# Buffering and load schedule of the residual tiles, with the depth of the weight ring, in a two-level Strassen–Winograd FFN kernel

A Trainium2 kernel in Tile, reviewed for correctness before it was run.

## The reference

~~~python
import numpy as np
import jax
import jax.numpy as jnp
def _softmax(x, axis=-1):
    return jax.nn.softmax(x, axis=axis)
def _gelu(x):
    return jax.nn.gelu(x, approximate=True)
def _silu(x):
    return jax.nn.silu(x)
def _sigmoid(x):
    return jax.nn.sigmoid(x)
def _layernorm(x, axis=-1, eps=1e-05):
    m = jnp.mean(x, axis=axis, keepdims=True)
    v = jnp.var(x, axis=axis, keepdims=True)
    return (x - m) / jnp.sqrt(v + eps)
def _scatter_add(tgt, idx, src, axis=0):
    return tgt.at[idx].add(src)
def _segment_sum(src, seg, n):
    return jax.ops.segment_sum(src, seg, n)
kernel_name = 'mk_adaln_ffn_d1_seqx_r4_e95f4a'
def setup_inputs(seed: int=0):
    np.random.seed(seed)
    _w = jnp.asarray
    def _rec_inputs():
        import jax
        import jax.numpy as jnp
        _rk = jax.random.key(seed)
        x = -7.109e-05 + 0.9999 * jax.random.normal(jax.random.fold_in(_rk, 1), (64, 64, 1024), jnp.float32)
        _lenS = 64 - jax.random.randint(jax.random.fold_in(_rk, 7), (64,), 0, max(1, 64 // 4) + 1, jnp.int32)
        _lenS2 = 64 - jax.random.randint(jax.random.fold_in(_rk, 8), (64,), 0, max(1, 64 // 4) + 1, jnp.int32)
        itok_B_0_15 = jax.random.randint(jax.random.fold_in(_rk, 11), (64,), 0, 16, jnp.int32)
        return (x, itok_B_0_15)
    x, itok_B_0_15 = _rec_inputs()
    def _L0_cond_setup():
        import jax, jax.numpy as jnp
        import numpy as np
        B, C, T = (64, 64, 1024)
        S, D = (16, 64)
        key = jax.random.key(seed)
        k1, k2, k3 = jax.random.split(key, 3)
        x = jax.random.normal(k1, (B, C, T), dtype=jnp.float32)
        condition = jax.random.randint(k2, (B,), 0, S, dtype=jnp.int64)
        bound = float(np.sqrt(6.0 / C))
        weights = jax.random.uniform(k3, (S, C, D), dtype=jnp.float32, minval=-bound, maxval=bound)
        return {'x': x, 'condition': condition, 'weights': weights}
    _L0_cond_all = _L0_cond_setup()
    _L0_cond_in = {k: v for k, v in _L0_cond_all.items() if k in ('weights',)}
    del _L0_cond_all
    def _L0_ffn_setup():
        import jax, jax.numpy as jnp
        import numpy as np
        BATCH, SEQ, D = (2, 512, 1024)
        K, TOPK, RANK = (64, 16, 16)
        ALPHA = 32.0
        SCALING = ALPHA / RANK
        key = jax.random.key(seed)
        k1, k2, k3, k4 = jax.random.split(key, 4)
        x = jax.random.normal(k1, (BATCH, SEQ, D), dtype=jnp.float32)
        A = jax.random.normal(k2, (K, RANK, D), dtype=jnp.float32) * 0.02
        B = jax.random.normal(k3, (K, D, RANK), dtype=jnp.float32) * 0.02
        Wr = jax.random.normal(k4, (K, D), dtype=jnp.float32) * 0.02
        return {'x': x, 'A': A, 'B': B, 'Wr': Wr}
    _L0_ffn_all = _L0_ffn_setup()
    _L0_ffn_in = {k: v for k, v in _L0_ffn_all.items() if k in ('A', 'B', 'Wr')}
    del _L0_ffn_all
    return {'x': x, 'itok_B_0_15': itok_B_0_15, 'L0_cond_weights': _L0_cond_in['weights'], 'L0_ffn_A': _L0_ffn_in['A'], 'L0_ffn_B': _L0_ffn_in['B'], 'L0_ffn_Wr': _L0_ffn_in['Wr']}
def reference(x, itok_B_0_15, L0_cond_weights, L0_ffn_A, L0_ffn_B, L0_ffn_Wr):
    import jax
    import jax.numpy as jnp
    def _L0_cond_ref(x, condition, weights):
        import jax, jax.numpy as jnp
        import numpy as np
        B, C, T = (64, 64, 1024)
        S, D = (16, 64)
        W = weights[condition]
        return jnp.einsum('bct,bcd->bdt', x, W)
    def _L0_ffn_ref(x, A, B, Wr):
        import jax, jax.numpy as jnp
        import numpy as np
        BATCH, SEQ, D = (2, 512, 1024)
        K, TOPK, RANK = (64, 16, 16)
        ALPHA = 32.0
        SCALING = ALPHA / RANK
        prefix = x.shape[:-1]
        xf = x.reshape(-1, x.shape[-1])
        N = xf.shape[0]
        scores = xf @ Wr.T
        top_vals, top_idx = jax.lax.top_k(scores, TOPK)
        gates = jax.nn.softmax(top_vals, axis=-1)
        G = jnp.zeros((N, K), xf.dtype).at[jnp.arange(N)[:, None], top_idx].set(gates)
        h = jnp.einsum('nd,krd->nkr', xf, A)
        out = jnp.einsum('nkr,kdr->nd', h * G[:, :, None], B)
        return (out * SCALING).reshape(*prefix, -1)
    x = x + _L0_ffn_ref(_L0_cond_ref(x, itok_B_0_15, L0_cond_weights), L0_ffn_A, L0_ffn_B, L0_ffn_Wr)
    return x
_drawn_inputs = setup_inputs
def setup_inputs(seed=0):
    import zlib
    import numpy as np
    out = dict(_drawn_inputs(seed))
    spreads = {}
    factors = {}
    for name, (base, spread) in spreads.items():
        noise = np.random.default_rng([zlib.crc32(name.encode()), seed]).standard_normal(out[name].shape)
        drawn = base * np.exp(spread * noise) if base else spread * noise
        out[name] = jnp.asarray(drawn.astype(out[name].dtype))
    for name, factor in factors.items():
        out[name] = (out[name] * factor).astype(out[name].dtype)
    return out
~~~

## The kernel before

This version deadlocked:

~~~text
DeadlockException: Deadlock detected!
Tile o_7_00_6614 (needed by I-6615, InstDMACopy from kernel.py::542) is waiting for a slot of tag 'o' of pool 'rp' (bufs=3); all of that tag's slots are held by o_6_00_6235, o_6_10_6237, o_6_11_6239.
If the tiles on a line above must be live at the same time, raise bufs= for their tag or give some of them another tag.
  line 808, in kernel: with tile.TileContext(nc) as tc:
~~~

~~~python
from contextlib import ExitStack
import concourse.bass as bass
import concourse.tile as tile
from concourse import mybir
from concourse.bass import ds, ts
from concourse.masks import make_identity
from concourse._compat import with_exitstack
F32 = mybir.dt.float32
I32 = mybir.dt.int32
AF = mybir.ActivationFunctionType
ALU = mybir.AluOpType
PSUM = bass.MemoryType.PSUM
P = 128
BANK = 512
TOPK = 16
SCALING = 2.0
TAKEN = -3.0e38
TPG = 4
CH = 4
HN = TPG * P // 2
HALF = BANK // 2
RING = 13
KC = 16
@with_exitstack
def kernel_body(
    ctx: ExitStack,
    tc: tile.TileContext,
    x: bass.AP,
    x_t: bass.AP,
    cond: bass.AP,
    cw: bass.AP,
    a_t: bass.AP,
    b_t: bass.AP,
    wr_t: bass.AP,
    out: bass.AP,
):
    nc = tc.nc
    N, T = x.shape
    B = cond.shape[1]
    C, D = N // B, cw.shape[1]
    KR = b_t.shape[0] * b_t.shape[3] * b_t.shape[2]
    K = wr_t.shape[1]
    NT = N // P
    NG = NT // TPG
    HT = T // 2
    assert 2 * C == P and C == D and KR == T and HT == BANK == CH * P and TOPK == 16
    assert 2 * K == P and NT % TPG == 0
    const = ctx.enter_context(tc.tile_pool(name="const", bufs=1))
    blocks = ctx.enter_context(tc.tile_pool(name="blocks", bufs=1))
    extra = ctx.enter_context(tc.tile_pool(name="extra", bufs=3))
    xp = ctx.enter_context(tc.tile_pool(name="xp", bufs=1))
    small = ctx.enter_context(tc.tile_pool(name="small", bufs=2))
    rp = ctx.enter_context(tc.tile_pool(name="rp", bufs=3))
    acc = ctx.enter_context(tc.tile_pool(name="acc", bufs=8, space=PSUM))
    ctx.enter_context(tc.manual_schedule())
    apool = ctx.enter_context(tc.tile_pool(name="apool", bufs=1, side="right"))
    first_group = ctx.enter_context(ExitStack())
    bpool = first_group.enter_context(tc.tile_pool(name="bpool", bufs=1, side="right"))
    mp0 = first_group.enter_context(tc.tile_pool(name="mp0", bufs=5, side="right"))
    bsum = first_group.enter_context(tc.tile_pool(name="bsum", bufs=4, side="right"))
    def add(o, a, b):
        nc.vector.tensor_tensor(o, a, b, ALU.add)
    def sub(o, a, b):
        nc.vector.tensor_tensor(o, a, b, ALU.subtract)
    xq = {}
    def load_x(g: int, i: int, j: int, queue=nc.sync):
        t = xq[g, i, j] = xp.tile([P, CH, HN], F32, tag=f"x{i}{j}", name=f"x_{g}_{i}{j}")
        queue.dma_start(t, x_t[g, i, j])
    def load_block(name, src, r, c, pool, parts=1):
        t = pool.tile(src.shape[2:], F32, name=name)
        for k in range(parts):
            s = ts(k, CH // parts)
            nc.sync.dma_start(t[:, s, :], src[r, c][:, s, :])
        return t
    cond_b = const.tile([P, B], I32)
    load_x(0, 0, 0, nc.scalar)
    a11 = load_block("a11", a_t, 0, 0, apool, 2)
    nc.scalar.dma_start(cond_b, cond.to_broadcast([P, B]))
    load_x(0, 1, 0)
    a21 = load_block("a21", a_t, 1, 0, apool)
    load_x(0, 0, 1)
    load_x(0, 1, 1)
    a12 = load_block("a12", a_t, 0, 1, apool)
    wr_sb = bpool.tile([P, 2 * CH, K], F32, name="wr_sb")
    nc.sync.dma_start(wr_sb, wr_t.rearrange("(c p) k -> p c k", p=P))
    a22 = load_block("a22", a_t, 1, 1, apool)
    b12 = load_block("b12", b_t, 0, 1, bpool)
    b22 = load_block("b22", b_t, 1, 1, bpool)
    b11 = load_block("b11", b_t, 0, 0, bpool)
    b21 = load_block("b21", b_t, 1, 0, bpool)
    row_i = const.tile([P, 1], I32)
    nc.gpsimd.iota(row_i, [[0, 1]], base=0, channel_multiplier=1)
    row = const.tile([P, 1], F32)
    nc.vector.tensor_copy(row[:C], row_i[:C])
    nc.vector.tensor_scalar(row[C:], row_i[C:], float(C), None, ALU.subtract)
    idx = const.tile([P, NT], I32)
    for j in range(2):
        h = slice(j * C, (j + 1) * C)
        nc.vector.tensor_scalar(
            idx[h],
            cond_b[h].rearrange("p (n j) -> p n j", j=2)[:, :, j],
            float(C),
            row[h],
            ALU.mult,
            ALU.add,
        )
    ident = const.tile([P, P], F32)
    make_identity(nc, ident)
    idle = acc.tile([P, P], F32, tag="acc", name="idle")
    for _ in range(10):
        nc.tensor.matmul(idle, lhsT=ident, rhs=ident, start=True, stop=True)
    two_i = bpool.tile([P, K], F32, name="two_i")
    nc.vector.tensor_tensor(two_i, ident[:, 0:K], ident[:, K:P], ALU.add)
    ws = {}
    def gather(g: int):
        w_st = small.tile([P, TPG, D], F32, tag="w_st", name=f"w_st_{g}")
        for i in range(TPG):
            n = g * TPG + i
            nc.gpsimd.indirect_dma_start(
                out=w_st[:, i, :],
                out_offset=None,
                in_=cw,
                in_offset=bass.IndirectOffsetOnAxis(ap=idx[:, n : n + 1], axis=0),
            )
        ws[g] = w_st
    gather(0)
    hb = {
        (i, j): blocks.tile([P, CH, HN], F32, name=f"hb{i}{j}") for i in range(2) for j in range(2)
    }
    gg = blocks.tile([P, TPG * P], F32, name="gg")
    def scores_t(st):
        g = st["g"]
        s = acc.tile([P, 2, HN], F32, tag="acc", name=f"st_{g}")
        for h in range(2):
            for c in range(2 * CH):
                e = slice((c % 2) * K, (c % 2 + 1) * K)
                nc.tensor.matmul(
                    s[e, h, :],
                    lhsT=wr_sb[:, c, :],
                    rhs=xq[g, c // CH, h][:, c % CH, :],
                    start=(h == 0 and c < 2),
                    stop=(c >= 2 * CH - 2),
                    skip_group_check=True,
                )
        st_sb = bpool.tile([P, 2 * HN], F32, tag="st_sb", name=f"st_sb_{g}")
        nc.scalar.copy(st_sb, s.rearrange("p h n -> p (h n)"))
        st["st"] = st_sb
    def turn(st):
        g = st["g"]
        sp = acc.tile([P, TPG, K], F32, tag="acc", name=f"sp_{g}")
        for i in range(TPG):
            nc.tensor.matmul(
                sp[:, i, :], lhsT=st["st"][:, ts(i, P)], rhs=two_i, start=True, stop=True
            )
        zr = bpool.tile([P, TPG, K], F32, tag="zr", name=f"zr_{g}")
        nc.scalar.copy(zr, sp)
        st["zr"] = zr
    def scores(st):
        g = st["g"]
        sw = acc.tile([P, TPG, K], F32, tag="acc", name=f"sw_{g}")
        for i in range(TPG):
            for j in range(2):
                r = slice(j * C, (j + 1) * C)
                if "zr" in st:
                    nc.tensor.matmul(
                        sw[r, i, :],
                        lhsT=ws[g][r, i, :],
                        rhs=st["zr"][r, i, :],
                        start=True,
                        stop=True,
                    )
                    continue
                for k in range(2):
                    nc.tensor.matmul(
                        sw[r, i, ts(k, K // 2)].rearrange("p (d k) -> p d k", d=2),
                        lhsT=ws[g][r, i, :],
                        rhs=halves(st["z"][i // 2, k])[r, i % 2, :, HALF:],
                        start=True,
                        stop=True,
                    )
        scs = small.tile([P, TPG, K], F32, tag="sc", name=f"sc_{g}", bufs=1)
        nc.scalar.copy(scs, sw)
        st["sc"] = scs
    def route_top(st):
        g, scs = st["g"], st["sc"]
        top = small.tile([P, TPG, 16], F32, tag="tops", name=f"tops_{g}", bufs=1)
        neg = small.tile([P, TPG], F32, tag="negs", name=f"negs_{g}", bufs=1)
        e = small.tile([P, TPG, K], F32, tag="es", name=f"es_{g}", bufs=1)
        total = small.tile([P, TPG], F32, tag="totals", name=f"totals_{g}", bufs=1)
        inv = small.tile([P, TPG], F32, tag="invs", name=f"invs_{g}", bufs=1)
        for i in range(TPG):
            nc.vector.max(top[:, i, 0:8], scs[:, i, :])
        nc.vector.tensor_scalar(neg, top[:, :, 0], -1.0, None, ALU.mult)
        st.update(top=top, neg=neg, e=e, total=total, inv=inv)
    def exps(st, *tiles):
        for i in tiles:
            nc.scalar.activation(
                st["e"][:, i, :],
                st["sc"][:, i, :],
                AF.Exp,
                bias=st["neg"][:, i : i + 1],
                scale=1.0,
            )
    def rest(st, *tiles):
        g, top, e, total, inv = (st[k] for k in ("g", "top", "e", "total", "inv"))
        for i in tiles:
            left = small.tile([P, K], F32, tag="left", name=f"left_{g}_{i}", bufs=1)
            left2 = small.tile([P, K], F32, tag="left2", name=f"left2_{g}_{i}", bufs=1)
            nc.vector.match_replace(
                out=left,
                in_to_replace=top[:, i, 0:8],
                in_values=st["sc"][:, i, :],
                imm_value=TAKEN,
            )
            nc.vector.max(top[:, i, 8:16], left)
            nc.vector.match_replace(
                out=left2, in_to_replace=top[:, i, 8:16], in_values=left, imm_value=TAKEN
            )
            nc.vector.scalar_tensor_tensor(
                e[:, i, :],
                left2,
                TAKEN,
                e[:, i, :],
                ALU.is_le,
                ALU.mult,
                accum_out=total[:, i : i + 1],
            )
            if i + 1 == TPG:
                nc.vector.reciprocal(inv, total)
                nc.vector.tensor_scalar(inv, inv, SCALING, None, ALU.mult)
    def scaled(st):
        st["g2"] = []
        for i in range(TPG):
            g2 = small.tile([P, 2, K], F32, tag=f"g2_{i}", name=f"g2_{st['g']}_{i}", bufs=1)
            nc.scalar.activation(
                g2,
                st["e"][:, i, :].unsqueeze(1).to_broadcast([P, 2, K]),
                AF.Copy,
                scale=st["inv"][:, i : i + 1],
            )
            st["g2"].append(g2)
    def gates(st):
        gp = acc.tile([P, TPG, P], F32, tag="acc", name=f"gp_{st['g']}")
        for i in range(TPG):
            nc.tensor.transpose(gp[:, i, :], st["g2"][i].rearrange("p a k -> p (a k)"), ident)
        nc.scalar.copy(gg.rearrange("p (i n) -> p i n", n=P), gp)
    def halves(m):
        return m.rearrange("p s (d k) -> p s d k", d=2)
    def gated(st, i, j):
        g, z = st["g"], st["z"].pop((i, j))
        zp = [acc.tile([P, CH, 2, D], F32, tag="acc", name=f"zp_{g}_{i}{j}_{b}") for b in range(2)]
        for c in range(CH):
            for s in range(2):
                for b in range(2):
                    r = slice(b * C, (b + 1) * C)
                    for e in range(2):
                        nc.tensor.matmul(
                            zp[b][e * D : (e + 1) * D, c, s, :],
                            lhsT=halves(z)[r, s, c // 2, ds(c % 2 * P + e * D, D)],
                            rhs=ws[g][r, 2 * i + s, :],
                            start=True,
                            stop=True,
                        )
        def tokens(t):
            return t.rearrange("p c (s b d) -> p c s b d", s=2, b=2)
        g_ij = tokens(gg[:, ts(i, HN)].unsqueeze(1).to_broadcast([P, CH, HN]))
        for b in range(2):
            nc.vector.tensor_tensor(
                tokens(hb[j, i])[:, :, :, b, :], zp[b], g_ij[:, :, :, b, :], ALU.mult
            )
    def left_sums(l):
        l11, l12, l21, l22 = l[0, 0], l[1, 0], l[0, 1], l[1, 1]
        ops = {"p1": l11, "p2": l12, "p4": l22}
        def tile_of(p):
            ops[p] = extra.tile([P, CH, HN], F32, tag="ex", name=f"sum_{p}")
            return ops[p]
        def s3():
            sub(l21, l11, l21)
            ops["p7"] = l21
        def s2():
            sub(tile_of("p6"), l22, ops["p7"])
        def s1():
            add(tile_of("p5"), ops["p6"], l11)
        def s4():
            sub(tile_of("p3"), l12, ops["p6"])
        def s1_s2():
            add(tile_of("p5"), l21, l22)
            sub(tile_of("p6"), ops["p5"], l11)
        return ops, {"s1": s1, "s2": s2, "s3": s3, "s4": s4, "s1_s2": s1_s2}
    LEAVES = ("p1", "p2", "p3", "p6", "p4", "p7", "p5")
    STAY = ("p1", "p2", "p3", "p5")
    RAW = ("p1", "p2", "p3")
    ORDER = {
        "h": ("p1", "p2", "p4", "p6", "p7", "p5", "p3"),
        "o": ("p1", "p7", "p4", "p6", "p5", "p2", "p3"),
    }
    FIRST = {
        "h": ("p1", "p2", "p5", "p6", "p7", "p4", "p3"),
        "o": ("p1", "p7", "p6", "p2", "p5", "p4", "p3"),
    }
    WIDTH = {"h": HALF + KC, "o": HALF}
    def quads(t, w):
        return [[t[:, 2 * i : 2 * i + 2, ts(j, w)] for j in range(2)] for i in range(2)]
    leaf_d = {}
    for k in "ho":
        for j in ORDER[k]:
            for p in LEAVES:
                if k == "o" or p not in STAY:
                    leaf_d[k, j, p] = tc.dram_tile([P, 2, WIDTH[k]], F32, name=f"{k}_{j}_{p}")
    for j, (r, c) in {"p1": (0, 0), "p2": (1, 0), "p3": (1, 1)}.items():
        (q11, _), (q21, q22) = quads(b_t[r, c], HALF)
        leaf_d.update({("o", j, "p1"): q11, ("o", j, "p2"): q21, ("o", j, "p3"): q22})
    def leaf_steps(k, j, block, pool):
        (q11, q12), (q21, q22) = quads(block, WIDTH[k])
        made = {}
        def staged(name):
            t = pool.tile([P, 2 * (HALF + KC)], F32, tag="leaf", name=name)
            return t[:, : 2 * WIDTH[k]].rearrange("p (c k) -> p c k", c=2)
        def raw():
            for t, p in ((q11, "p1"), (q21, "p2"), (q22, "p3")):
                nc.sync.dma_start(leaf_d[k, j, p], t)
        def step(op_, p, a, b):
            def f():
                made[p] = staged(f"{k}s_{j}_{p}")
                op_(made[p], *(made[v] if isinstance(v, str) else v for v in (a, b)))
                nc.sync.dma_start(leaf_d[k, j, p], made[p])
            return f
        if k == "o":
            steps = [
                step(sub, "p5", q12, q11),
                step(sub, "p6", q22, "p5"),
                step(sub, "p4", q21, "p6"),
                step(sub, "p7", q22, q12),
            ]
            return steps if j in RAW else [raw] + steps
        stay.update({(k, j, "p1"): q11, (k, j, "p2"): q21, (k, j, "p3"): q22, (k, j, "p5"): q12})
        return [
            step(sub, "p7", q22, q12),
            lambda: sub(q12, q12, q11),
            step(sub, "p6", q22, q12),
            step(sub, "p4", q21, "p6"),
        ]
    parents, to_fetch, ring, stay = [], [], [], {}
    def order_of_use():
        for n in range(len(parents) + 1):
            for p in LEAVES:
                m = n - 1 if p in ("p3", "p4") else n
                if 0 <= m < len(parents):
                    par = parents[m]
                    if par["level"] == 2 and (par["kind"] == "o" or p not in STAY):
                        to_fetch.append((par["kind"], par["j"], p))
    def fetch():
        if to_fetch:
            key = to_fetch.pop(0)
            t = pools["bp"].tile([P, 2 * (HALF + KC)], F32, tag="b", name="l{}_{}_{}".format(*key))
            t = t[:, : 2 * WIDTH[key[0]]].rearrange("p (c k) -> p c k", c=2)
            nc.sync.dma_start(t, leaf_d[key])
            ring.append((key, t))
    def weights(k, j, p):
        if (k, j, p) in stay:
            return stay[k, j, p]
        key, t = ring.pop(0)
        assert key == (k, j, p)
        return t
    pools = {"mp": mp0}
    def parent(kind, st, j, level, left, whole, done):
        g = st["g"]
        par = {"kind": kind, "g": g, "j": j, "level": level, "done": done}
        width = WIDTH[kind] if g > 1 else HALF
        def begin():
            name = f"m_{g}_{kind}_{j}"
            if g and kind == "h":
                m = pools["zp"].tile([P, 2, 2 * (HALF + KC)], F32, tag="z", name=name)
            else:
                m = pools["mp"].tile([P, 2, BANK], F32, tag="m", name=name)
            v = halves(m)[:, :, :, :width]
            par.update(m=m, v=v, q=[[v[:, i, k, :] for k in range(2)] for i in range(2)])
            par.update(bank={}, val={}, width=width)
        def whole_w(c):
            w = whole[j][:, c, :]
            return w.rearrange("p (d k) -> p d k", d=2)[:, :, :HALF] if kind == "h" else w
        def half(s):
            par["bank"][s] = acc.tile([P, BANK], F32, tag="acc", name=f"{kind}_{g}_{j}_{s}")
            for c in range(CH):
                piece(s, c)
            copy_out(s)
        def copy_out(s):
            b = par["bank"][s].rearrange("p (d k) -> p d k", d=2)
            nc.scalar.copy(par["v"][:, s, :, :], b)
        def piece(s, c):
            nc.tensor.matmul(
                par["bank"][s],
                lhsT=left()[j][:, c, ts(s, P)],
                rhs=whole_w(c),
                start=c == 0,
                stop=c == CH - 1,
                skip_group_check=True,
            )
        def both():
            for s in range(2):
                par["bank"][s] = acc.tile([P, BANK], F32, tag="acc", name=f"{kind}_{g}_{j}_{s}")
            for c in range(CH):
                for s in range(2):
                    piece(s, c)
            for s in range(2):
                copy_out(s)
        def prepare():
            lp = pools["lp"]
            t1, t2, t3, t4 = (
                lp.tile([P, 2, P], F32, tag=n, name=f"l_{n}", bufs=1 if n == "t2" else 2)
                for n in ("t1", "t2", "t3", "t4")
            )
            (l11, l21), (l12, l22) = quads(left()[j], P)
            add(t1, l21, l22)
            sub(t2, t1, l11)
            sub(t3, l11, l21)
            sub(t4, l12, t2)
            par["leaf"] = dict(p1=l11, p2=l12, p3=t4, p4=l22, p5=t1, p6=t2, p7=t3)
        def mm(bank, p, first):
            w, v = weights(kind, j, p), par["leaf"][p]
            for c in range(2):
                nc.tensor.matmul(
                    bank,
                    lhsT=v[:, c, :],
                    rhs=w[:, c, :width],
                    start=first and c == 0,
                    stop=c == 1,
                    skip_group_check=True,
                )
            if (kind, j, p) not in stay:
                fetch()
        par.update(begin=begin, half=half, both=both, prepare=prepare, mm=mm)
        return par
    def run(par, before, after, hooks):
        two = par and par["level"] == 2
        tail = before and before["level"] == 2
        def bank(n):
            par["bank"][n] = acc.tile(
                [P, par["width"]],
                F32,
                tag="acc",
                name=f"{par['kind']}_{par['g']}_{par['j']}_{n}",
            )
            return par["bank"][n]
        def copied(n):
            lt = pools["lt"].tile(
                [P, HALF + KC], F32, tag=n, name=f"l_{n}", bufs=2 if n == "a" else 1
            )
            par["val"][n] = lt[:, : par["width"]]
            nc.scalar.copy(par["val"][n], par["bank"]["x"])
        def part(pr, i, j, n, v):
            add(pr["q"][i][j], pr["bank"][n], pr["val"][v])
        def third():
            before["mm"](before["bank"]["x"], "p3", False)
            nc.scalar.copy(before["q"][0][1], before["bank"]["x"])
        def fourth():
            before["mm"](before["bank"]["w"], "p4", False)
            part(before, 1, 0, "w", "a")
        if par:
            par["begin"]()
        if two:
            par["mm"](bank("x"), "p1", True)
            copied("r1")
            par["mm"](bank("y"), "p2", True)
            part(par, 0, 0, "y", "r1")
        elif par and hooks["both"]:
            par["both"]()
        elif par:
            par["half"](0)
        if tail:
            third()
        if two:
            par["mm"](par["bank"]["x"], "p6", False)
            copied("a")
        if tail:
            fourth()
        for f in hooks["mid"]:
            f()
        if after and after["level"] == 2:
            after["prepare"]()
        for f in hooks["late"]:
            f()
        if two:
            par["mm"](bank("w"), "p7", True)
            par["mm"](par["bank"]["x"], "p5", False)
            copied("b")
            part(par, 1, 1, "w", "b")
        elif par and not hooks["both"]:
            par["half"](1)
        if before:
            before["done"](before["m"], before["v"])
        for f in hooks["end"]:
            f()
    def finish(par, st):
        o, q = st["os"][0, 1], par["q"]
        for s, k, v in ((0, 0, q[0][0]), (1, 1, q[1][1]), (0, 1, par["val"]["b"]), (1, 0, par["val"]["a"])):
            add(o[:, s, ts(k, HALF)], o[:, s, ts(k, HALF)], v)
        z = acc.tile([P, HALF], F32, tag="acc", name="last_z")
        for s, k, p, b, queue in ((0, 1, "p3", z, nc.sync), (1, 0, "p4", par["bank"]["w"], nc.scalar)):
            par["mm"](b, p, p == "p3")
            add(o[:, s, ts(k, HALF)], b, o[:, s, ts(k, HALF)])
            queue.dma_start(out[ts(st["g"] * TPG + s, P), ts(1, BANK)], o[:, s, :])
    def z_parents(st, order, levels, whole):
        st["z"] = {}
        held, m_, v_ = set(), {}, {}
        def acc_to(a, b):
            add(v_[a], v_[a], v_[b])
        def done(j):
            def f(m, v):
                m_[j], v_[j] = m, v
                held.add(j)
                if j == "p2":
                    acc_to("p2", "p1")
                    st["z"][0, 0] = m
                elif j == "p6":
                    acc_to("p1", "p6")
                elif j == "p3":
                    acc_to("p1", "p3")
                    st["z"][0, 1] = m_["p1"]
                if j == "p7":
                    assert "p6" in held
                    acc_to("p7", "p1")
                if {"p7", "p4"} <= held and (1, 0) not in held:
                    held.add((1, 0))
                    acc_to("p4", "p7")
                    st["z"][1, 0] = m_["p4"]
                if {"p7", "p4", "p5"} <= held and (1, 1) not in held:
                    held.add((1, 1))
                    acc_to("p7", "p5")
                    st["z"][1, 1] = m_["p7"]
                    acc_to("p1", "p5")
            return f
        return [
            parent("h", st, j, n, lambda: st["x_ops"], whole, done(j))
            for j, n in zip(order, levels)
        ]
    def load_res(st, *quarters):
        g = st["g"]
        st.setdefault("os", {})
        for i, j in quarters:
            o = st["os"][i, j] = rp.tile([P, 2, BANK], F32, tag="o", name=f"o_{g}_{i}{j}")
            nc.sync.dma_start(
                o,
                x[ds((g * TPG + 2 * i) * P, 2 * P), ts(j, BANK)].rearrange("(s p) t -> p s t", p=P),
            )
    def o_parents(st, order, levels, whole):
        g = st["g"]
        m_ = {}
        def into(i, j, t, last=False):
            o = st["os"][i, j]
            add(o, o, t)
            if last:
                nc.sync.dma_start(
                    out[ds((g * TPG + 2 * i) * P, 2 * P), ts(j, BANK)].rearrange(
                        "(s p) t -> p s t", p=P
                    ),
                    o,
                )
        def late():
            if {"p2", "p5", "p4"} <= m_.keys():
                into(0, 1, m_["p5"])
        def done(j):
            def f(m, v):
                m_[j] = m
                if j == "p1":
                    into(0, 0, m)
                elif j == "p2":
                    into(0, 0, m, True)
                    late()
                elif j == "p6":
                    add(m_["p1"], m_["p1"], m)
                    into(1, 0, m_["p1"], {"p7", "p4"} <= m_.keys())
                elif j == "p4":
                    into(1, 0, m, {"p7", "p6"} <= m_.keys())
                    late()
                elif j == "p7":
                    into(1, 1, m)
                    into(1, 0, m, {"p4", "p6"} <= m_.keys())
                elif j == "p5":
                    assert {"p6", "p7"} <= m_.keys()
                    add(m, m, m_["p1"])
                    into(1, 1, m, True)
                    late()
                else:
                    into(0, 1, m, True)
            return f
        return [
            parent("o", st, j, n, lambda: st["h_ops"], whole, done(j))
            for j, n in zip(order, levels)
        ]
    at2 = apool.tile([P, CH, 2 * (HALF + KC)], F32, name="at2")
    at3 = apool.tile([P, CH, 2 * (HALF + KC)], F32, name="at3")
    at4 = apool.tile([P, CH, 2 * (HALF + KC)], F32, name="at4")
    ar = {"p1": a11, "p2": a21, "p3": a22, "p4": at4, "p5": a12, "p6": at2, "p7": at3}
    bt2 = bpool.tile([P, CH, BANK], F32, name="bt2")
    bt3 = bpool.tile([P, CH, BANK], F32, name="bt3")
    br = {"p1": b11, "p2": b21, "p3": b22, "p4": b21, "p5": b12, "p6": bt2, "p7": bt3}
    sts = [{"g": g} for g in range(NG)]
    for k, g in (
        [("h", 0), ("o", 0), ("h", 1)]
        + [(k, n) for g in range(2, NG) for k, n in (("h", g), ("o", g - 1))]
        + [("o", NG - 1)]
    ):
        st = sts[g]
        order = (ORDER if g else FIRST)[k]
        st[k] = len(parents)
        if k == "h":
            lv = {0: (1,) * 7, 1: (1, 1, 2, 2, 2, 2, 2)}.get(g, (2,) * 7)
            parents += z_parents(st, order, lv, ar)
        else:
            parents += o_parents(st, order, (2,) * 7 if g else (1,) * 7, br)
    order_of_use()
    hooks = [{"mid": [], "late": [], "end": [], "both": False} for _ in parents + [None]]
    hooks[0]["both"] = True
    def at(n, when, f, *args):
        hooks[n][when].append(lambda: f(*args))
    def x_operands(st):
        l = {(i, j): xq[st["g"], i, j] for i in range(2) for j in range(2)}
        st["x_ops"], st["x_sums"] = left_sums(l)
    def h_operands(st):
        st["h_ops"], st["h_sums"] = left_sums(hb)
    def sums(st, which, *steps):
        for s in steps:
            st[which][s]()
    def a_sums(which):
        t1, t2, t3, t4 = a12, at2, at3, at4
        if which == 1:
            sub(t1, a12, a11)
        elif which == 2:
            sub(t2, a22, t1)
        elif which == 3:
            sub(t3, t2, a11)
        else:
            sub(t4, a21, t2)
    def b_sums(which):
        if which == 1:
            sub(b12, b12, b11)
        elif which == 2:
            sub(bt2, b22, b12)
        elif which == 3:
            sub(bt3, bt2, b11)
        else:
            sub(b21, b21, bt2)
    def steps_of(lst, n):
        for _ in range(n):
            if lst:
                lst.pop(0)()
    b_steps = [
        f for j in ("p2", "p1", "p3", "p5", "p6", "p7", "p4") for f in leaf_steps("o", j, br[j], bsum)
    ]
    a_steps = [f for j in ("p5", "p6", "p7", "p4", "p3") for f in leaf_steps("h", j, ar[j], bsum)]
    late_steps = []
    def a_leaf(j):
        late_steps.extend(leaf_steps("h", j, ar[j], pools["al"]))
    def second_level():
        first_group.close()
        for n, b in (("bp", RING), ("lp", 2), ("lt", 2), ("zp", 6), ("mp", 3), ("al", 2)):
            pools[n] = ctx.enter_context(tc.tile_pool(name=n, bufs=b, reuse_waits="tile"))
    def fetches(n):
        for _ in range(n):
            fetch()
    st, nxt = sts[0], sts[1]
    h, o = st["h"], st["o"]
    x_operands(st)
    a_sums(1)
    sums(st, "x_sums", "s1_s2")
    a_sums(2)
    at(h + 1, "mid", a_sums, 3)
    at(h + 1, "end", scores_t, st)
    at(h + 1, "end", sums, st, "x_sums", "s3")
    at(h + 2, "mid", turn, st)
    at(h + 2, "mid", a_sums, 4)
    at(h + 2, "end", scores, st)
    at(h + 3, "mid", route_top, st)
    at(h + 3, "mid", sums, st, "x_sums", "s4")
    at(h + 3, "end", exps, st, 0, 1, 2, 3)
    at(h + 4, "mid", rest, st, 0, 1, 2, 3)
    at(h + 4, "end", scaled, st)
    at(h + 4, "end", b_sums, 1)
    at(h + 5, "mid", gates, st)
    at(h + 5, "mid", gated, st, 0, 0)
    at(h + 5, "end", b_sums, 2)
    at(h + 6, "mid", b_sums, 3)
    at(h + 6, "end", h_operands, st)
    at(o, "mid", gated, st, 1, 0)
    at(o, "mid", sums, st, "h_sums", "s3")
    at(o, "end", gated, st, 1, 1)
    at(o, "end", sums, st, "h_sums", "s2")
    at(o + 1, "mid", gated, st, 0, 1)
    at(o + 2, "mid", sums, st, "h_sums", "s1")
    at(o + 3, "mid", sums, st, "h_sums", "s4")
    at(o + 4, "mid", b_sums, 4)
    for k, n in ((h + 4, 2), (h + 5, 5), (h + 6, 1), (o + 1, 4), (o + 3, 4), (o + 5, 4)):
        at(k, "end", steps_of, a_steps, n)
    for k, n in ((h + 6, 4), (o, 1), (o + 1, 3), (o + 2, 6), (o + 3, 3), (o + 4, 5), (o + 5, 2)):
        at(k, "end", steps_of, b_steps, n)
    at(o + 6, "mid", steps_of, b_steps, 5)
    at(o + 6, "end", steps_of, b_steps, 99)
    at(h + 1, "mid", gather, 1)
    for i, j in ((0, 0), (1, 0), (0, 1), (1, 1)):
        at(o, "end", load_x, 1, i, j)
    at(o + 2, "mid", x_operands, nxt)
    at(o + 2, "mid", scores_t, nxt)
    at(o + 3, "mid", turn, nxt)
    at(o + 3, "end", sums, nxt, "x_sums", "s3")
    at(o + 4, "mid", scores, nxt)
    at(o + 4, "end", route_top, nxt)
    at(o + 5, "mid", exps, nxt, 0, 1)
    at(o + 5, "end", exps, nxt, 2, 3)
    at(o + 6, "late", rest, nxt, 0)
    st = nxt
    h, o = st["h"], st["o"]
    at(h + 0, "mid", fetches, 5)
    at(h + 0, "end", fetches, 5)
    at(h + 1, "mid", fetches, RING - 10)
    for n in range(3):
        at(h + n, "late", rest, st, n + 1)
    at(h + 3, "mid", scaled, st)
    at(h + 3, "end", gates, st)
    at(h + 6, "mid", gated, st, 0, 0)
    at(h + 6, "mid", gated, st, 1, 0)
    at(h + 8, "mid", gated, st, 1, 1)
    at(h + 8, "mid", gated, st, 0, 1)
    at(h + 2, "end", a_leaf, "p1")
    at(h + 3, "mid", a_leaf, "p2")
    for n in range(8):
        at(h + 3 + n // 2, ("late", "end")[n % 2], steps_of, late_steps, 1)
    for st in sts[2:]:
        n = st["h"] + 7
        last = st["g"] + 1 == NG
        at(n + 1, "mid", scores, st)
        at(n + 1, "late", route_top, st)
        at(n + 2, "mid", exps, st, 0, 1)
        at(n + 2, "end", exps, st, 2, 3)
        for i in range(TPG):
            at(n + (3 + i // 2 if last else 4 + i), ("late", "end")[last and i % 2], rest, st, i)
        at(n + (5 if last else 8), "mid", scaled, st)
        at(n + (5 if last else 8), "late", gates, st)
        m = n + (5 if last else 8)
        at(m, "end", gated, st, 0, 0)
        at(m, "end", gated, st, 1, 0)
        m = n + (7 if last else 9)
        at(m, "mid", gated, st, 1, 1)
        at(m, "mid", gated, st, 0, 1)
    for st in sts:
        g, h, o = st["g"], st["h"], st["o"]
        if not g:
            at(h + 2, "mid", load_res, st, (0, 0), (1, 0), (1, 1))
        else:
            if g > 1:
                at(h - 1, "mid", x_operands, st)
                at(h + 1, "mid" if g == 2 else "late", sums, st, "x_sums", "s3")
            at(h + 1, "end", sums, st, "x_sums", "s2")
            at(h + 2, "end", sums, st, "x_sums", "s1")
            at(h + 3, "end", sums, st, "x_sums", "s4")
            at(o - 2, "end", h_operands, st)
            at(o - 1, "end", sums, st, "h_sums", "s3")
            at(o + 0, "end", sums, st, "h_sums", "s2")
            at(o + 1, "end", sums, st, "h_sums", "s1")
            at(o + 2, "end", sums, st, "h_sums", "s4")
            at(o - 4, "mid", load_res, st, (0, 0), (1, 0), (1, 1))
            if g + 1 < NG:
                at(h + 3, "mid", gather, g + 1)
                at(h + 3, "end", load_x, g + 1, 0, 0)
                at(h + 4, "end", load_x, g + 1, 1, 0)
                at(h + 5, "mid", load_x, g + 1, 1, 1)
                at(h + 6, "mid", load_x, g + 1, 0, 1)
        at(o + 5, "mid", load_res, st, (0, 1))
    for n, par in enumerate(parents):
        if n == sts[1]["h"]:
            second_level()
        after = parents[n + 1] if n + 1 < len(parents) else None
        run(par, parents[n - 1] if n else None, after, hooks[n])
    finish(parents[-1], sts[-1])
_OUT = (64, 64, 1024)
def kernel(x, itok_B_0_15, L0_cond_weights, L0_ffn_A, L0_ffn_B, L0_ffn_Wr):
    import numpy as np
    import concourse.bacc as bacc
    from concourse.bass_utils import run_bass_kernel_spmd
    B, C, T = x.shape
    K, R, _ = L0_ffn_A.shape
    rows = np.asarray(x).reshape(B * C, T)
    def in_blocks(*ts_):
        parts = [t.reshape(2, CH, P, 2, 2, -1).transpose(0, 3, 2, 1, 4, 5) for t in ts_]
        return np.concatenate(parts, -1).reshape(2, 2, P, CH, -1)
    laid = {
        "x": rows,
        "x_t": rows.reshape(-1, 2, HN, 2, CH, P).transpose(0, 3, 1, 5, 4, 2),
        "cond": np.asarray(itok_B_0_15).reshape(1, B),
        "cw": np.asarray(L0_cond_weights).reshape(-1, L0_cond_weights.shape[2]),
        "a_t": in_blocks(
            np.asarray(L0_ffn_A).transpose(2, 1, 0).reshape(T, R * K), np.asarray(L0_ffn_Wr).T
        ),
        "b_t": in_blocks(np.asarray(L0_ffn_B).transpose(2, 0, 1).reshape(R * K, T)),
        "wr_t": np.asarray(L0_ffn_Wr).T,
    }
    nc = bacc.Bacc("TRN2", target_bir_lowering=False, num_devices=1)
    arrays, args = {}, []
    for name, a in laid.items():
        a = np.ascontiguousarray(a)
        arrays[f"in_{name}_dram"] = a
        args.append(
            nc.dram_tensor(
                f"in_{name}_dram", a.shape, mybir.dt.from_np(a.dtype), kind="ExternalInput"
            ).ap()
        )
    out = nc.dram_tensor("out_dram", (B * C, T), F32, kind="ExternalOutput").ap()
    with tile.TileContext(nc) as tc:
        kernel_body(tc, *args, out)
    r = run_bass_kernel_spmd(nc, [arrays], core_ids=[0])
    return r.results[0]["out_dram"].reshape(_OUT)
~~~

## The change

The four residual quarters of a token group each get their own slot in `rp`, so a whole group can be loaded ahead of its output products. For the last group, whose output products directly follow those of the group before, the four loads are spread over four consecutive parents, in the order in which the earlier group stores its quarters. The weight ring gives up one slot to pay for part of the extra SBUF.

~~~diff
--- before.py
+++ after.py
@@ -18,9 +18,9 @@
 TPG = 4
 CH = 4
 HN = TPG * P // 2
 HALF = BANK // 2
-RING = 13
+RING = 12
 KC = 16
 @with_exitstack
 def kernel_body(
     ctx: ExitStack,
@@ -49,9 +49,9 @@
     blocks = ctx.enter_context(tc.tile_pool(name="blocks", bufs=1))
     extra = ctx.enter_context(tc.tile_pool(name="extra", bufs=3))
     xp = ctx.enter_context(tc.tile_pool(name="xp", bufs=1))
     small = ctx.enter_context(tc.tile_pool(name="small", bufs=2))
-    rp = ctx.enter_context(tc.tile_pool(name="rp", bufs=3))
+    rp = ctx.enter_context(tc.tile_pool(name="rp", bufs=4))
     acc = ctx.enter_context(tc.tile_pool(name="acc", bufs=8, space=PSUM))
     ctx.enter_context(tc.manual_schedule())
     apool = ctx.enter_context(tc.tile_pool(name="apool", bufs=1, side="right"))
     first_group = ctx.enter_context(ExitStack())
@@ -741,12 +741,13 @@
         at(m, "end", gated, st, 1, 0)
         m = n + (7 if last else 9)
         at(m, "mid", gated, st, 1, 1)
         at(m, "mid", gated, st, 0, 1)
+    QUARTERS = ((1, 0), (1, 1), (0, 0), (0, 1))
     for st in sts:
         g, h, o = st["g"], st["h"], st["o"]
         if not g:
-            at(h + 2, "mid", load_res, st, (0, 0), (1, 0), (1, 1))
+            at(h + 2, "mid", load_res, st, *QUARTERS)
         else:
             if g > 1:
                 at(h - 1, "mid", x_operands, st)
                 at(h + 1, "mid" if g == 2 else "late", sums, st, "x_sums", "s3")
@@ -757,16 +758,16 @@
             at(o - 1, "end", sums, st, "h_sums", "s3")
             at(o + 0, "end", sums, st, "h_sums", "s2")
             at(o + 1, "end", sums, st, "h_sums", "s1")
             at(o + 2, "end", sums, st, "h_sums", "s4")
-            at(o - 4, "mid", load_res, st, (0, 0), (1, 0), (1, 1))
+            for k, q in enumerate(QUARTERS):
+                at(o - 2 + k if g + 1 == NG else o - 4, "mid", load_res, st, q)
             if g + 1 < NG:
                 at(h + 3, "mid", gather, g + 1)
                 at(h + 3, "end", load_x, g + 1, 0, 0)
                 at(h + 4, "end", load_x, g + 1, 1, 0)
                 at(h + 5, "mid", load_x, g + 1, 1, 1)
                 at(h + 6, "mid", load_x, g + 1, 0, 1)
-        at(o + 5, "mid", load_res, st, (0, 1))
     for n, par in enumerate(parents):
         if n == sts[1]["h"]:
             second_level()
         after = parents[n + 1] if n + 1 < len(parents) else None
~~~

## The check

The check is the build for the chip, then a run in the instruction-level simulator with its race detector on. The run must end, and the outputs must be finite and agree with the reference within bounds. The ways it can end:

A. it passes
B. a data race: two accesses to the same memory (SBUF, PSUM or DRAM) that nothing orders, a PSUM bank conflict among them
C. a semaphore race: a wait that different increments can meet, or an increment or clear that is not ordered with a wait and can change what the wait sees
D. deadlock or hang: instructions wait on each other for ever, whether the build finds the cycle, the simulator stops, or the run times out
E. NaN or inf turns up in an output or on the way
F. wrong values: finite, but they differ from the reference by more than the check allows
G. a read of memory that was never written or still holds another tile's data, or an access out of bounds
H. the build refuses the kernel: no space, an operand or instruction that the hardware rules do not allow, or a check of the builder such as low-precision accumulation
I. the chip stops the program with an error

## The review, before the run

**Slots of tag `o` (the old deadlock).** With NG = 8 the parents start at h0=0, o0=7, h1=14, h2=21, o1=28, …, h7=91, o6=98, o7=105.
- Groups 1 to 6 load at `o - 4`. The previous group's last `done` runs at `o(g-1)+7`, at least three parents earlier, so all four slots are free.
- Group 7 loads at 103, 104, 105 and 106, "mid".
- Group 6 follows `ORDER["o"]`. It stores (1,0) in `done(p6)` at the end of run 102, (1,1) at 103, (0,0) at 104 and (0,1) at 105.
- `QUARTERS` asks in exactly that order, one run later each time, so the deadlock is closed.
- First uses also follow the loads: (0,0) is loaded at 105 and used at the end of 106; (1,1) is loaded at 104 and used at the end of 107.

**Tag `m`, three slots.** The output parents peak at p1, p5 and p2 in run 103, then p5, p2 and p3 in run 104. That fits.

**Races.** The residual loads, the adds and the stores go through tiles that Tile orders. The PSUM code is unchanged. No new unordered pair was found.

**SBUF space, bytes per partition.** `rp` grows by 4096 and the ring shrinks by 2176. The ring exists only after `first_group.close()`, so the two phases need separate sums.

Left pools, alive in both phases:
- const 960, blocks 18432, extra 12288, xp 16384, small 7008.
- rp 4 × 4096 = 16384.
- Sum 71456.

`apool`, also in both phases: seven tiles of [P, 4, 544], 7 × 8704 = 60928.

Second phase:
- bp 12 × 2176 = 26112, lp 7168, lt 4352, zp 26112, mp 12288, al 4352. Sum 80384.
- Total 71456 + 60928 + 80384 = 212768.

First phase:
- bpool: `wr_sb` 2048, four b blocks 32768, `two_i` 256, `st_sb` 2048, `zr` 1024, `bt2` and `bt3` 16384. Sum 54528.
- `mp0` 5 × 4096 = 20480, `bsum` 4 × 2176 = 8704.
- Total 71456 + 60928 + 54528 + 20480 + 8704 = 216096.

The Trainium skill's SBUF page gives about 208 KiB usable per partition on trn2, which is 212992.
- The second phase fits with 224 bytes to spare; `RING = 13` would have needed 214944.
- The first phase is 3104 bytes over. The old first phase was 212000 and fitted with 992 left.
- Lowering `RING` gives nothing back to the first phase.

No late allocation rescues it. All four group-0 residual tiles are loaded at `h + 2` and live into o0, while `bpool`, `mp0` and `bsum` are all in use.

**A second doubt, behind the first.** This concerns `fetch()` against `late_steps`.
- Twelve leaves are prefetched in runs 14 and 15, and each non-resident product fetches one more.
- Entry 14 of `to_fetch` is (h, p1, p6), for parent 21. It is fetched after the third consumption, at p6 of run 17.
- The step that stores that leaf is popped at "late" of run 18.
- In program order the read comes before the write to the DRAM tile. The old ring of 13 fetched it earlier still. If the build succeeded, this could bring unwritten DRAM into the products.

**Safe by reading.** Residual shapes are [P, 2, 512] on both sides of the DMA. All matmul operands are F32. `ring` pops in the order of `to_fetch`, guarded by `assert key == (k, j, p)`. `fetches(RING - 10)` gives 5 + 5 + 2 = 12, equal to the pool's slots. `finish` finds `os[0, 1]` loaded at run 106. Numerics are unchanged.

**Least trust:** `rp` with `bufs=4` beside `first_group`'s pools.

Chances: A 5%, B 1%, C 1%, D 3%, E 4%, F 1%, G 5%, H 79%, I 1%.

Forecast: H

## The result

The version was refused by the build.

~~~text
ValueError: Not enough space for pool "bsum" with 8.5 kb per partition, max_allocated=0 in MemoryType.SB. There was 5.3125 kb per partition left
  Pool allocated at kernel.py:60
  line 810, in kernel: kernel_body(tc, *args, out)
~~~

## The repair

A later version passed the same check. Against the failing version:

~~~diff
--- before.py
+++ after.py
@@ -19,7 +19,7 @@
 CH = 4
 HN = TPG * P // 2
 HALF = BANK // 2
-RING = 12
+RING = 13
 KC = 16
 @with_exitstack
 def kernel_body(
@@ -50,13 +50,13 @@
     extra = ctx.enter_context(tc.tile_pool(name="extra", bufs=3))
     xp = ctx.enter_context(tc.tile_pool(name="xp", bufs=1))
     small = ctx.enter_context(tc.tile_pool(name="small", bufs=2))
-    rp = ctx.enter_context(tc.tile_pool(name="rp", bufs=4))
     acc = ctx.enter_context(tc.tile_pool(name="acc", bufs=8, space=PSUM))
     ctx.enter_context(tc.manual_schedule())
     apool = ctx.enter_context(tc.tile_pool(name="apool", bufs=1, side="right"))
     first_group = ctx.enter_context(ExitStack())
     bpool = first_group.enter_context(tc.tile_pool(name="bpool", bufs=1, side="right"))
     mp0 = first_group.enter_context(tc.tile_pool(name="mp0", bufs=5, side="right"))
+    rp0 = first_group.enter_context(tc.tile_pool(name="rp0", bufs=3, side="right"))
     bsum = first_group.enter_context(tc.tile_pool(name="bsum", bufs=4, side="right"))
     def add(o, a, b):
         nc.vector.tensor_tensor(o, a, b, ALU.add)
@@ -310,11 +310,13 @@
     for j, (r, c) in {"p1": (0, 0), "p2": (1, 0), "p3": (1, 1)}.items():
         (q11, _), (q21, q22) = quads(b_t[r, c], HALF)
         leaf_d.update({("o", j, "p1"): q11, ("o", j, "p2"): q21, ("o", j, "p3"): q22})
-    def leaf_steps(k, j, block, pool):
+    def leaf_steps(k, j, block, pool, tag="leaf"):
         (q11, q12), (q21, q22) = quads(block, WIDTH[k])
         made = {}
         def staged(name):
-            t = pool.tile([P, 2 * (HALF + KC)], F32, tag="leaf", name=name)
+            if tag == "z":
+                return pool.tile([P, 2, 2 * (HALF + KC)], F32, tag=tag, name=name)[:, :, : WIDTH[k]]
+            t = pool.tile([P, 2 * (HALF + KC)], F32, tag=tag, name=name)
             return t[:, : 2 * WIDTH[k]].rearrange("p (c k) -> p c k", c=2)
         def raw():
             for t, p in ((q11, "p1"), (q21, "p2"), (q22, "p3")):
@@ -362,7 +364,7 @@
         key, t = ring.pop(0)
         assert key == (k, j, p)
         return t
-    pools = {"mp": mp0}
+    pools = {"mp": mp0, "rp": rp0}
     def parent(kind, st, j, level, left, whole, done):
         g = st["g"]
         par = {"kind": kind, "g": g, "j": j, "level": level, "done": done}
@@ -407,7 +409,7 @@
         def prepare():
             lp = pools["lp"]
             t1, t2, t3, t4 = (
-                lp.tile([P, 2, P], F32, tag=n, name=f"l_{n}", bufs=1 if n == "t2" else 2)
+                lp.tile([P, 2, P], F32, tag=n, name=f"l_{n}")
                 for n in ("t1", "t2", "t3", "t4")
             )
             (l11, l21), (l12, l22) = quads(left()[j], P)
@@ -467,6 +469,8 @@
             par["both"]()
         elif par:
             par["half"](0)
+        if before and not tail:
+            before["done"](before["m"], before["v"])
         if tail:
             third()
         if two:
@@ -487,7 +491,7 @@
             part(par, 1, 1, "w", "b")
         elif par and not hooks["both"]:
             par["half"](1)
-        if before:
+        if tail:
             before["done"](before["m"], before["v"])
         for f in hooks["end"]:
             f()
@@ -538,7 +542,7 @@
         g = st["g"]
         st.setdefault("os", {})
         for i, j in quarters:
-            o = st["os"][i, j] = rp.tile([P, 2, BANK], F32, tag="o", name=f"o_{g}_{i}{j}")
+            o = st["os"][i, j] = pools["rp"].tile([P, 2, BANK], F32, tag="o", name=f"o_{g}_{i}{j}")
             nc.sync.dma_start(
                 o,
                 x[ds((g * TPG + 2 * i) * P, 2 * P), ts(j, BANK)].rearrange("(s p) t -> p s t", p=P),
@@ -651,10 +655,10 @@
     a_steps = [f for j in ("p5", "p6", "p7", "p4", "p3") for f in leaf_steps("h", j, ar[j], bsum)]
     late_steps = []
     def a_leaf(j):
-        late_steps.extend(leaf_steps("h", j, ar[j], pools["al"]))
+        late_steps.extend(leaf_steps("h", j, ar[j], pools["zp"], "z"))
     def second_level():
         first_group.close()
-        for n, b in (("bp", RING), ("lp", 2), ("lt", 2), ("zp", 6), ("mp", 3), ("al", 2)):
+        for n, b in (("bp", RING), ("lp", 2), ("lt", 2), ("zp", 6), ("mp", 3), ("rp", 4)):
             pools[n] = ctx.enter_context(tc.tile_pool(name=n, bufs=b, reuse_waits="tile"))
     def fetches(n):
         for _ in range(n):
@@ -712,7 +716,7 @@
     h, o = st["h"], st["o"]
     at(h + 0, "mid", fetches, 5)
     at(h + 0, "end", fetches, 5)
-    at(h + 1, "mid", fetches, RING - 10)
+    at(h + 1, "end", fetches, RING - 10)
     for n in range(3):
         at(h + n, "late", rest, st, n + 1)
     at(h + 3, "mid", scaled, st)
@@ -721,10 +725,11 @@
     at(h + 6, "mid", gated, st, 1, 0)
     at(h + 8, "mid", gated, st, 1, 1)
     at(h + 8, "mid", gated, st, 0, 1)
-    at(h + 2, "end", a_leaf, "p1")
-    at(h + 3, "mid", a_leaf, "p2")
-    for n in range(8):
-        at(h + 3 + n // 2, ("late", "end")[n % 2], steps_of, late_steps, 1)
+    at(h + 1, "mid", a_leaf, "p1")
+    at(h + 2, "mid", a_leaf, "p2")
+    for n in (1, 2):
+        at(h + n, "mid" if n == 1 else "late", steps_of, late_steps, 2)
+        at(h + n, "end", steps_of, late_steps, 2)
     for st in sts[2:]:
         n = st["h"] + 7
         last = st["g"] + 1 == NG
@@ -746,7 +751,8 @@
     for st in sts:
         g, h, o = st["g"], st["h"], st["o"]
         if not g:
-            at(h + 2, "mid", load_res, st, *QUARTERS)
+            at(h + 2, "mid", load_res, st, (0, 0), (1, 1), (1, 0))
+            at(o + 5, "mid", load_res, st, (0, 1))
         else:
             if g > 1:
                 at(h - 1, "mid", x_operands, st)
~~~

## Which parts matter

Each of these was run through the same check:

- only the part of the repair at lines 60 to 313 (from `bsum = first_group.enter_context(tc.tile_pool(name="bsum", bufs=4, sid`) of the failing version: was refused by the build, as before
- only the part of the repair at lines 470 to 490 (from `if tail:`) of the failing version: was refused by the build, as before
- only the part of the repair at lines 715 to 749 (from `at(h + 1, "mid", fetches, RING - 10)`) of the failing version: was refused by the build, as before
- the repair without its part at lines 22 to 53 (from `RING = 12`) of the failing version: passed the check
- the repair without its part at lines 470 to 490 (from `if tail:`) of the failing version: deadlocked ("DeadlockException: Deadlock detected! / Tile w_st_3_1614 (needed by I-1617, InstDMACopy from kernel.py::119) is waiting for a slot of tag 'w_st' of pool 'small' (bufs=2); all of that tag's slots are held by w_st_1_267, w_st_2_1127. / Tile hs_p2_p7_1072 (needed by I-1073, InstTensorTensor from kernel.py::64) is waiting for a slot of tag 'z' of pool 'zp' (bufs=6); all of that tag's slots are held by hs_p1_p4_1035, hs_p1_p6_1032, hs_p1_p7_1002, m_1_h_p1_954, m_1_h_p2_995, m_1_h_p4_1040.")
- the repair without its part at lines 715 to 749 (from `at(h + 1, "mid", fetches, RING - 10)`) of the failing version: deadlocked ("DeadlockException: Deadlock detected! / Tile w_st_2_1107 (needed by I-1110, InstDMACopy from kernel.py::119) is waiting for a slot of tag 'w_st' of pool 'small' (bufs=2); all of that tag's slots are held by w_st_0_145, w_st_1_267. / Tile o_0_01_328 (needed by I-329, InstDMACopy from kernel.py::546) is waiting for a slot of tag 'o' of pool 'rp0' (bufs=3); all of that tag's slots are held by o_0_00_326, o_0_10_322, o_0_11_324.")

## Why

The fault is `rp = ctx.enter_context(tc.tile_pool(name="rp", bufs=4))`. The fourth slot of tag `o` costs another [P, 2, 512] F32 tile, 4096 bytes per partition. `rp` is entered on the outer `ctx`, so this cost also falls in the first phase, while `bpool`, `mp0` and `bsum` are open.

**First phase, bytes per partition, counted from tile shapes with small tiles padded to 32:**
- const 960, blocks 18432, extra 12288, xp 16384, small 7008, rp 16384: 71456.
- apool: seven [P, 4, 544] tiles, 60928.
- bpool 54528, and mp0 5 × 4096 = 20480.
- Sum before `bsum`: 207392.

`bsum` has four slots of 2 × 272 × 4 = 2176 bytes, 8704 in all, which is the message's 8.5 kb. The message reports 5.3125 kb left, or 5440 bytes. The shortage is therefore 3264 bytes, less than the added 4096. With `bufs=3` the same count leaves 832 bytes over. That agrees with the earlier version, which got past allocation and ended in a deadlock.

`RING = 12` saves 2176 bytes, but in `bp`, which `second_level()` opens only after `first_group.close()`. It returns nothing to the first phase.

**What the repair does about space.** It splits the residual pool by phase. `rp0` has `bufs=3` and lives in `first_group`. `("rp", 4)` is opened in `second_level()`. `load_res` takes its tile from `pools["rp"]`. The first phase is back at 212000 bytes. Group 0 goes back to three early loads, with (0, 1) at `o + 5`, while later groups have four slots. This is a real cure: the space is no longer asked for.

**What the runs decide:**
- The part with the new `rp0` line, alone, is refused as before. It leaves `load_res` on the old `rp`.
- The repair without its lines 22 to 53 passes. So neither `RING = 13` nor deleting the old `rp` line is needed; with `load_res` redirected, that pool gets no tiles.
- Each of the parts at 470 to 490 and 715 to 749, alone, is refused as before. Neither touches first-phase space.

**Those two parts are still needed inside this repair.** Without 715 to 749, group 0 loads all of `QUARTERS` at `h + 2`. In code order `o_0_10`, `o_0_11` and `o_0_00` come first and fill `rp0`; `o_0_01` then waits. The holders are released only after the adds and stores of group 0's output parents, which come later in code; the stores are also issued on `nc.sync`.

Without 470 to 490, `hs_p2_p7_1072` finds all six `z` slots held by tiles written before it. A reading that fits, which the message does not show, starts at the first run after `second_level()`. The "mid" fetches there may need space that `first_group` has just given up. The store of `o_0_01`, now in `rp0`, stands at that run's end, behind them on `nc.sync`. The stores that release the `hs_` tiles would then be stuck too. The repair moves level-1 `done` ahead of the fetches.

**Not settled.** Moving the late leaf staging from `al` to `zp`, and the `lp` buffer change, were not run separately. By count, `RING = 12` with the old `al` and `lp` takes 212768 bytes in the second phase, against about 212832 implied by the message; not run. The block at 715 to 749 also moves the leaf steps earlier, so that `(h, p1, p6)` is stored before it is fetched. Whether the old order would have failed on that account is not shown by any run. Of the smaller repairs that were run, the one without lines 22 to 53 passed.

## On a chip

Nothing reaches a chip, because the build stops while placing pools. The limit nevertheless follows from the chip's memory and its reserved scratch: the Trainium skill's page "SBUF — State Buffer" gives 224 KiB active per partition less 16 KiB of DMA-descriptor scratch, about 208 KiB, and the first phase asks for 216096 bytes by count, so the tiles could not all be placed without taking from that scratch.

## The review in hindsight

The review was right in letter and cause. The deciding step was to sum the two phases separately and see that "Lowering `RING` gives nothing back to the first phase."

Its figure is slightly off. It took the limit as 212992 and found the first phase "3104 bytes over". The message gives 8704 − 5440 = 3264. By the same tile count, the builder had 160 bytes less available, from a source not shown. The second-phase margin of "224 bytes to spare" would then be 64. Neither changes the outcome.

Closing the old deadlock by the order of `QUARTERS` against group 6's stores is supported: the repair keeps the last group's `o - 2 + k` schedule and passes.

The doubt about `late_steps` and `fetch()` holds by counting in program order: the leaf is the fifteenth entry, fetched in run 17 and stored at "late" of run 18. The repair moves those steps earlier. No run isolates that doubt, since the build stopped first and the variant with the old order deadlocked over other slots.

## What to carry to other kernels

When a change raises `bufs` on one pool and pays for it in another, sum SBUF for every phase and check that both pools are alive in the same ones; memory saved in a pool opened later pays nothing earlier. If only the later phase needs the extra slot, give each phase its own pool. Then recheck slot counts and code order around the phase change: here two variants of the pool move that left out a matching schedule change deadlocked.
